# A change to a kernel

A Trainium2 kernel in Tile for eight cores. Each change is traced through the code before it is run; then its result is given, and at the end why.

## The inputs

From the reference program:

~~~python
kernel_name = 'mk_xattn_ffn_d1_seqx_r4_a3f61a'
~~~

The reference program's inputs, by name, type and shape, before any split over the cores:

~~~text
x: bfloat16 [2, 1024, 256]
ctx_1024: bfloat16 [2, 64, 256]
L0_xattn_Wq: bfloat16 [256, 16, 64]
L0_xattn_Wk: bfloat16 [256, 16, 64]
L0_xattn_Wv: bfloat16 [256, 16, 64]
L0_xattn_Wth1: bfloat16 [16, 16]
L0_xattn_Wth2: bfloat16 [16, 16]
L0_xattn_Wo: bfloat16 [16, 64, 256]
L0_ffn_centroids: bfloat16 [8, 256]
L0_ffn_ln_g: bfloat16 [256]
L0_ffn_ln_b: bfloat16 [256]
L0_ffn_w1: bfloat16 [8, 256, 1024]
L0_ffn_b1: bfloat16 [8, 1024]
L0_ffn_w2: bfloat16 [8, 1024, 256]
L0_ffn_b2: bfloat16 [8, 256]
~~~

## The kernel

This version passes the check below.

~~~python
import numpy as np
from concourse import mybir
F32 = mybir.dt.float32
BF = mybir.dt.bfloat16
ALU = mybir.AluOpType
ACT = mybir.ActivationFunctionType
AX = mybir.AxisListType
NE = 8
CAP = 256
NLEV = 4
EPS = 1e-5
EDGES = [-17.0, -5.0, -2.0, -1.0, -0.6, -0.3, 0.0, 0.3, 0.6, 0.9, 1.2, 1.5, 1.8, 2.2, 3.0, 6.0]
TOP = 17.0
SIG = 1.0 / 34.0
def const_table():
    p = np.arange(128)
    k = (p % 16).astype(np.float64)
    L = 0.5 + np.array(EDGES) * SIG
    W = np.diff(np.array(EDGES + [TOP])) * SIG
    dL = np.diff(L, prepend=0.0)
    dW = np.diff(W, prepend=0.0)
    cols = []
    sel = (k[:, None] == np.arange(16)[None, :]).astype(np.float64)
    cols.append(sel)
    selb = sel.copy()
    selb[:, 0] = 64.0
    cols.append(selb)
    cols.append(dW[None, :] * k[:, None] / 16.0 + dL[None, :])
    cols.append(np.tile(dW, (128, 1)))
    for lev in range(2, NLEV + 1):
        sc = 16.0 ** -(lev - 2)
        a = np.full((128, 16), sc / 16.0)
        f = -sc / 16.0 if lev == NLEV else -sc * 15.0 / 256.0
        a[:, 0] = k * f
        cols.append(a)
    cols.append(L[(p % 16)][:, None])
    cols.append(p[:, None] % 8 == np.arange(8)[None, :])
    return np.concatenate(cols, axis=1).astype(np.float32)
def input_shard_spec():
    return {
        "x": ("core_a", ("core_b", "hbm"), None),
        "ctx_1024": ("core_a", None, None),
    }
def kernel(tc, ins, outs):
    nc = tc.nc
    pe, act, dve, pool, sp = nc.tensor, nc.scalar, nc.vector, nc.gpsimd, nc.sync
    out = outs[0]
    GROUPS = [list(range(8))]
    with tc.sbuf_pool(name="sb", bufs=1) as sb:
        def T(shape, dt, name, tag=None, bufs=1):
            return sb.tile(shape, dt, name=name, tag=tag or name, bufs=bufs)
        tab = const_table()
        NT = tab.shape[1]
        tabd = nc.inline_tensor(tab)
        order = tc.manual_schedule()
        order.__enter__()
        warm = T([128, 256], BF, "warm")
        dve.memset(warm[:], 0.0)
        dum = T([128, 8], F32, "dum")
        xs = T([128, 2, 256], BF, "xs")
        ctx = T([64, 256], BF, "ctx")
        act.activation(out=dum[0:1, 0:1], in_=warm[0:1, 0:1], func=ACT.Exp)
        act.dma_start(out=xs[:], in_=ins["x"][0, :, :].rearrange("(s p) c -> p s c", p=128))
        wk = T([128, 2, 1024], BF, "wk")
        wq = T([128, 2, 1024], BF, "wq")
        wv = T([128, 2, 1024], BF, "wv")
        wo = T([128, 8, 256], BF, "wo")
        srcq = ins["L0_xattn_Wq"].rearrange("(t p) h d -> p t (h d)", p=128)
        srck = ins["L0_xattn_Wk"].rearrange("(t p) h d -> p t (h d)", p=128)
        srcv = ins["L0_xattn_Wv"].rearrange("(t p) h d -> p t (h d)", p=128)
        srco = ins["L0_xattn_Wo"].rearrange("(j a) d c -> (a d) j c", a=2)
        for hf in range(2):
            c = slice(hf * 512, hf * 512 + 512)
            sp.dma_start(out=wq[:, :, c], in_=srcq[:, :, c])
            if hf == 0:
                sp.dma_start(out=ctx[:], in_=ins["ctx_1024"][0, :, :])
            sp.dma_start(out=wk[:, :, c], in_=srck[:, :, c])
        th = T([16, 32], BF, "th")
        sp.dma_start(out=th[:, 0:16], in_=ins["L0_xattn_Wth1"][:, :])
        sp.dma_start(out=th[:, 16:32], in_=ins["L0_xattn_Wth2"][:, :])
        sp.dma_start(out=wv[:], in_=srcv)
        ct = T([128, NT], F32, "ct")
        sp.dma_start(out=ct[:], in_=tabd[:, :])
        sp.dma_start(out=wo[:], in_=srco)
        cen = T([8, 256], BF, "cen")
        sp.dma_start(out=cen[:], in_=ins["L0_ffn_centroids"][:, :])
        gB = T([8, 256], BF, "gB")
        sp.dma_start(out=gB[:], in_=ins["L0_ffn_ln_g"][:].partition_broadcast(8))
        rows = T([68, 128], BF, "rows")
        sp.dma_start(out=rows[0:64, :], in_=ins["L0_ffn_b1"].rearrange("e (m f) -> (e m) f", f=128))
        sp.dma_start(out=rows[64:66, :], in_=ins["L0_ffn_ln_g"].rearrange("(t p) -> t p", p=128))
        sp.dma_start(out=rows[66:68, :], in_=ins["L0_ffn_ln_b"].rearrange("(t p) -> t p", p=128))
        w1, w2 = [], []
        def load_expert(e):
            a = T([128, 2, 1024], BF, f"w1_{e}")
            d1 = sp.dma_start(out=a[:], in_=ins["L0_ffn_w1"][e, :, :].rearrange("(t p) f -> p t f", p=128))
            b = T([128, 8, 256], BF, f"w2_{e}")
            d2 = sp.dma_start(out=b[:], in_=ins["L0_ffn_w2"][e, :, :].rearrange("(m p) c -> p m c", p=128))
            w1.append(a)
            w2.append(b)
            return d1, d2
        load_expert(0)
        idf = T([128, 128], F32, "idf")
        pool.memset(idf[:], 0.0)
        pool.affine_select(out=idf[:], in_=idf[:], compare_op=ALU.not_equal, fill=1.0, base=0,
                           pattern=[[-1, 128]], channel_multiplier=1)
        idb = T([128, 128], BF, "idb")
        dve.tensor_copy(idb[:], idf[:])
        nidb = T([128, 128], BF, "nidb")
        dve.tensor_scalar(out=nidb[:], in0=idf[:], scalar1=-1.0, scalar2=None, op0=ALU.mult)
        epsT = T([128, 2], F32, "epsT")
        pool.memset(epsT[:, 0:1], EPS)
        pool.memset(epsT[:, 1:2], EPS * EPS)
        Tz = []
        for i in range(2):
            z = T([128, 16], F32, f"Tz{i}")
            pool.memset(z[:], 0.0)
            Tz.append(z)
        ones = T([1, 128], BF, "ones")
        pool.memset(ones[:], 1.0)
        mh = T([128, 2], F32, "mh")
        pool.memset(mh[:], -0.5)
        bd = T([128, 8, 16], F32, "bd")
        pool.memset(bd[:], 1.0)
        pool.affine_select(out=bd[:], in_=bd[:], compare_op=ALU.is_ge, fill=0.0, base=0,
                           pattern=[[-16, 8], [0, 16]], channel_multiplier=1)
        pool.affine_select(out=bd[:], in_=bd[:], compare_op=ALU.is_ge, fill=0.0, base=15,
                           pattern=[[16, 8], [0, 16]], channel_multiplier=-1)
        sel = ct[:, 0:16]
        dWt = ct[:, 48:64]
        Al = {lev: ct[:, 64 + 16 * (lev - 2):80 + 16 * (lev - 2)] for lev in range(2, NLEV + 1)}
        t1 = ct[:, NT - 9:NT - 8]
        j16 = T([128, 16], F32, "j16")
        selb = T([128, 16], BF, "selb")
        sel16 = T([128, 16], BF, "sel16")
        cg = T([8, 256], F32, "cg")
        with tc.psum_pool(name="psA", bufs=1) as psA:
            def G(shape, dt, name):
                return psA.tile(shape, dt, name=name, tag="g", bufs=3)
            def MM(shape, dt, name):
                return psA.tile(shape, dt, name=name, tag="m", bufs=2)
            wps = psA.tile([128, 256], F32, name="wps", tag="d", bufs=1)
            def fill(n):
                for _ in range(n):
                    pe.matmul(wps[:], lhsT=warm[:, 0:128], rhs=warm[:], start=True, stop=True)
            cx_ps = G([128, 2, 64], BF, "cx_ps")
            ctxT = T([128, 2, 64], BF, "ctxT")
            fill(11)
            def ctx_t():
                for t in range(2):
                    pe.transpose(cx_ps[:, t, :], ctx[:, t * 128:(t + 1) * 128], idb[0:64, 0:64])
                act.copy(ctxT[:], cx_ps[:])
            mv1 = T([128, 2, 2], F32, "mv1")
            r1 = T([128, 2], F32, "r1")
            st1 = T([128, 2, 6], F32, "st1")
            xn = T([128, 2, 256], BF, "xn")
            def x_stats():
                for s in range(2):
                    dve.bn_stats(out=st1[:, s, :], in_=xs[:, s, :])
                for s in range(2):
                    dve.bn_aggr(out=mv1[:, s, :], in_=st1[:, s, :])
                pool.tensor_scalar(out=r1[:], in0=mv1[:, :, 1], scalar1=EPS, scalar2=None, op0=ALU.add)
                pool.tensor_tensor(out=r1[:], in0=r1[:], in1=mh[:], op=ALU.pow)
            def x_norm():
                for s in range(2):
                    dve.tensor_scalar(out=xn[:, s, :], in0=xs[:, s, :], scalar1=mv1[:, s, 0:1], scalar2=r1[:, s:s + 1], op0=ALU.subtract, op1=ALU.mult)
            kT = T([128, 8, 64], BF, "kT")
            wqT = T([128, 8, 256], BF, "wqT")
            Pm = T([128, 2, 64, 16], BF, "Pm")
            xnT = T([128, 2, 256], BF, "xnT")
            P_ps = [MM([128, 2, 2, 4, 64], F32, f"P_ps{t}") for t in range(2)]
            def wq_half(hf):
                for q in range(2):
                    p = G([128, 2, 256], BF, f"wqT_ps{hf}{q}")
                    for jj in range(2):
                        for t in range(2):
                            j = hf * 4 + q * 2 + jj
                            pe.transpose(p[:, jj, t * 128:(t + 1) * 128], wq[:, t, j * 128:(j + 1) * 128], idb[:])
                    j0 = hf * 4 + q * 2
                    (act.copy if hf and not q else dve.tensor_copy)(wqT[:, j0:j0 + 2, :], p[:])
            def wk_half(hf):
                kp_ = G([128, 4, 64], F32, f"kT_ps{hf}")
                for jj in range(4):
                    j = hf * 4 + jj
                    for t in range(2):
                        pe.matmul(kp_[:, jj, :], lhsT=wk[:, t, j * 128:(j + 1) * 128], rhs=ctxT[:, t, :], start=(t == 0), stop=(t == 1))
                act.copy(kT[:, hf * 4:hf * 4 + 4, :], kp_[:])
            def p_half(hf):
                for t in range(2):
                    for jj in range(4):
                        j = hf * 4 + jj
                        for a in range(2):
                            pe.matmul(P_ps[t][:, a, hf, jj, :], lhsT=wqT[a * 64:a * 64 + 64, j, t * 128:(t + 1) * 128],
                                      rhs=kT[a * 64:a * 64 + 64, j, :], start=True, stop=True)
                for a in range(2):
                    for t in range(2):
                        (act.copy if t else dve.tensor_copy)(
                            Pm[:, t, :, hf * 8 + a:hf * 8 + 8:2].rearrange("p k j -> p j k"), P_ps[t][:, a, hf, :, :])
            rep = T([16, 2, 128], BF, "rep")
            pool.tensor_scalar(out=rep[:, 0, :].rearrange("p (k h) -> p k h", h=16), in0=idb[0:16, 0:16].unsqueeze(1).to_broadcast([16, 8, 16]),
                               scalar1=0.125, scalar2=None, op0=ALU.mult)
            x_stats()
            wq_half(0)
            ctx_t()
            fill(2)
            wk_half(0)
            x_norm()
            wq_half(1)
            wk_half(1)
            p_half(0)
            xnT_ps = G([128, 2, 256], BF, "xnT_ps")
            for s in range(2):
                for t in range(2):
                    pe.transpose(xnT_ps[:, t, s * 128:(s + 1) * 128], xn[:, s, t * 128:(t + 1) * 128], idb[:])
            p_half(1)
            act.copy(xnT[:], xnT_ps[:])
            pool.tensor_copy(rep[:, 1, :].rearrange("p (h k) -> p h k", k=8), th[:, 16:32].unsqueeze(2).to_broadcast([16, 16, 8]))
            mx_ps = G([128, 32], F32, "mx_ps")
            pe.matmul(mx_ps[:, 0:16], lhsT=rep[:, 0, :], rhs=th[:, 0:16], start=True, stop=True)
            pe.matmul(mx_ps[:, 16:32], lhsT=rep[:, 1, :], rhs=idb[0:16, 0:16], start=True, stop=True)
            wm1 = T([128, 8, 16], BF, "wm1")
            wm2 = T([128, 8, 16], BF, "wm2")
            mxs = T([128, 32], F32, "mxs")
            dve.tensor_copy(mxs[:], mx_ps[:])
            pool.tensor_tensor(out=wm1[:], in0=mxs[:, 0:16].unsqueeze(1).to_broadcast([128, 8, 16]), in1=bd[:], op=ALU.mult)
            pool.tensor_tensor(out=wm2[:], in0=mxs[:, 16:32].unsqueeze(1).to_broadcast([128, 8, 16]), in1=ct[:, NT - 8:NT].unsqueeze(2).to_broadcast([128, 8, 16]), op=ALU.mult)
            pool.tensor_copy(sel16[:], sel)
            pool.tensor_copy(selb[:], ct[:, 16:32])
            pool.tensor_tensor(out=cg[:], in0=cen[:], in1=gB[:], op=ALU.mult)
            vp = G([128, 8, 64], F32, "vT_ps")
            vT = T([128, 8, 64], BF, "vT")
            def v_half(hf):
                for j in range(hf * 4, hf * 4 + 4):
                    for t in range(2):
                        pe.matmul(vp[:, j, :], lhsT=wv[:, t, j * 128:(j + 1) * 128], rhs=ctxT[:, t, :], start=(t == 0), stop=(t == 1))
            v_half(0)
            v_half(1)
            act.copy(vT[:].rearrange("p j (b a) -> p j a b", a=8), vp[:].rearrange("p j (a b) -> p j a b", b=8))
            R2 = T([128, 8, 256], BF, "R2")
            rdr = nc.dram_tensor("rdr", [8, 128, 256], BF)
            Rm = T([128, 8, 256], BF, "Rm")
            def r_quarter(q):
                p = G([128, 2, 256], F32, f"R_ps{q}")
                for jj in range(2):
                    j = q * 2 + jj
                    for a in range(2):
                        pe.matmul(p[a * 64:a * 64 + 64, jj, :], lhsT=vT[a * 64:a * 64 + 64, j, :], rhs=wo[a * 64:a * 64 + 64, j, :], start=True, stop=True)
                (act.copy if q else dve.tensor_copy)(R2[:, q * 2:q * 2 + 2, :], p[:])
                sp.dma_start(out=rdr[q * 2:q * 2 + 2, :, :].rearrange("j p c -> p j c"), in_=R2[:, q * 2:q * 2 + 2, :])
            LT = T([128, 8, 256], BF, "LT")
            for kk in range(4):
                p = G([128, 2, 256], F32, f"LT_ps{kk}")
                for j in range(2):
                    kt = kk * 2 + j
                    for t in range(2):
                        pe.matmul(p[:, j, :], lhsT=Pm[:, t, kt * 8:(kt + 1) * 8, :], rhs=xnT[:, t, :], start=(t == 0), stop=(t == 1))
                (act.copy if kk % 2 else dve.tensor_copy)(LT[:, kk * 2:kk * 2 + 2, :], p[:])
            jc = T([8, 256], F32, "jc")
            ss = T([8, 1], F32, "ss")
            r_quarter(0)
            r_quarter(1)
            mp = [MM([128, 1024], F32, f"mix_ps{s}") for s in range(2)]
            for s in range(2):
                for kt in range(8):
                    pe.matmul(mp[s][:, kt * 128:(kt + 1) * 128], lhsT=LT[:, kt, s * 128:(s + 1) * 128], rhs=wm1[:],
                              start=(kt % 4 == 0), stop=True, skip_group_check=True)
                if s == 0:
                    r_quarter(2)
                    r_quarter(3)
            act.activation(out=jc[:], in_=cg[:], func=ACT.Square, accum_out=ss[:])
            for lo, hi in ((0, 4), (4, 6), (6, 8)):
                sp.dma_start(out=Rm[lo * 16:hi * 16, :, :], in_=rdr[lo:hi, :, :].rearrange("j (b t) c -> (j b) t c", t=8))
            b2r = T([1, 8, 256], BF, "b2r")
            sp.dma_start(out=b2r[:], in_=ins["L0_ffn_b2"][:, :].unsqueeze(0))
            load_expert(1)
            b2B = T([128, 8, 256], BF, "b2B")
            sp.dma_start(out=b2B[:], in_=ins["L0_ffn_b2"][:, :].partition_broadcast(128))
            load_expert(2)
            pool.tensor_scalar(out=ss[:], in0=ss[:], scalar1=1e-30, scalar2=None, op0=ALU.add)
            pool.tensor_tensor(out=ss[:], in0=ss[:], in1=mh[0:8, 0:1], op=ALU.pow)
            pool.tensor_scalar(out=cg[:], in0=cg[:], scalar1=ss[:], scalar2=SIG, op0=ALU.mult, op1=ALU.mult)
            cols = T([128, 68], F32, "cols")
            cTr = T([128, 2, 8, 16], F32, "cTr")
            E = []
            for s in range(2):
                mxv = T([128, 16], BF, f"mxv{s}")
                dve.tensor_reduce(out=mxv[:], in_=mp[s][:].rearrange("p (k i) -> p i k", i=16), axis=AX.X, op=ALU.max)
                for b in range(2):
                    pe.matmul(mp[s][:, b * 512:(b + 1) * 512], lhsT=nidb[:], rhs=mxv[:].unsqueeze(1).to_broadcast([128, 32, 16]),
                              start=False, stop=True, skip_group_check=True)
                Es = T([128, 1024], BF, f"E{s}")
                act.activation(out=Es[:], in_=mp[s][:], func=ACT.Exp)
                E.append(Es)
                fill(2 - s)
            pTs, yats, eTs, zps, zbp, zbs = [], [], [], [], [], []
            def e_t(s):
                eT_ps = G([128, 8, 128], BF, f"eT_ps{s}")
                for kt in range(8):
                    pe.transpose(eT_ps[:, kt, :], E[s][:, kt * 128:(kt + 1) * 128], idb[:])
                eT = T([128, 8, 128], BF, f"eT{s}")
                (act.copy if s else dve.tensor_copy)(eT[:], eT_ps[:])
                eTs.append(eT)
            def z_sum(s):
                z_ps = G([128, 16], F32, f"z_ps{s}")
                for kt in range(8):
                    pe.matmul(z_ps[:], lhsT=eTs[s][:, kt, :], rhs=sel16[:], start=(kt == 0), stop=(kt == 7))
                rz = T([128, 16], F32, f"rz{s}")
                dve.reciprocal(out=rz[:], in_=z_ps[:])
                rzr = T([128, 8, 16], BF, f"rzr{s}")
                (act.copy if s else dve.tensor_copy)(rzr[:], rz[:].unsqueeze(1).to_broadcast([128, 8, 16]))
                zps.append(rzr)
            def z_bc(s):
                zb = G([128, 128], F32, f"zb{s}")
                pe.matmul(zb[:], lhsT=zps[s][:].rearrange("p a b -> p (a b)"), rhs=idb[:], start=True, stop=True)
                zbt = T([128, 128], BF, f"zbs{s}")
                (act.copy if s else dve.tensor_copy)(zbt[:], zb[:])
                zbs.append(zbt)
            def p_t(s):
                zbt = zbs[s]
                pT = T([128, 8, 128], BF, f"pT{s}")
                dve.tensor_tensor(out=pT[:], in0=eTs[s][:], in1=zbt[:].unsqueeze(1).to_broadcast([128, 8, 128]), op=ALU.mult)
                pTs.append(pT)
            U = T([128, 8, 256], BF, "U")
            def u_quarter(q):
                p = G([128, 2, 256], F32, f"U_ps{q}")
                for jj in range(2):
                    pe.matmul(p[:, jj, :], lhsT=wm2[:], rhs=Rm[:, q * 2 + jj, :], start=True, stop=True)
                (dve.tensor_copy if q == 3 else act.copy)(U[:, q * 2:q * 2 + 2, :], p[:])
            e_t(0)
            fill(2)
            col_ps = G([128, 68], BF, "col_ps")
            pe.transpose(col_ps[:], rows[:], idb[0:68, 0:68])
            act.copy(cols[:], col_ps[:])
            cT_ps = G([128, 2, 8], F32, "cT_ps")
            for t in range(2):
                pe.transpose(cT_ps[:, t, :], cg[:, t * 128:(t + 1) * 128], idf[0:8, 0:8])
            for t in range(2):
                act.copy(cTr[:, t, :, :], cT_ps[:, t, :].unsqueeze(2).to_broadcast([128, 8, 16]))
            e_t(1)
            z_sum(0)
            fill(4)
            z_bc(0)
            u_quarter(0)
            z_sum(1)
            p_t(0)
            u_quarter(1)
            fill(2)
            z_bc(1)
            u_quarter(2)
            u_quarter(3)
            p_t(1)
            act.activation(out=dum[0:1, 2:3], in_=cols[0:1, 0:1], func=ACT.Sqrt, scale=0.0)
            nrm = T([128, 2, 256], F32, "nrm")
            mv2 = T([128, 2, 2], F32, "mv2")
            st2 = T([128, 2, 6], F32, "st2")
            r3 = T([128, 2], F32, "r3")
            r2 = T([128, 2], F32, "r2")
            x1 = T([128, 2, 256], F32, "x1")
            nT_ps = [G([128, 2, 128], F32, f"nT_ps{s}") for s in range(2)]
            for s in range(2):
                yat = MM([128, 256], F32, f"yat{s}")
                yats.append(yat)
                pe.matmul(yat[:], lhsT=idb[:], rhs=xs[:, s, :], start=True, stop=False)
                for kt in range(8):
                    pe.matmul(yat[:], lhsT=pTs[s][:, kt, :], rhs=U[:, kt, :], start=False, stop=(kt == 7))
            def bn(s):
                dve.bn_stats(out=st2[:, s, :], in_=yats[s][:])
            def ag(s):
                dve.bn_aggr(out=mv2[:, s, :], in_=st2[:, s, :])
                act.activation(out=r3[:, s:s + 1], in_=mv2[:, s, 1:2], func=ACT.Sqrt, bias=epsT[:, 1:2], scale=1.0 + EPS)
            def rc(s):
                dve.reciprocal(out=r3[:, s:s + 1], in_=r3[:, s:s + 1])
            def nm(s):
                dve.tensor_scalar(out=nrm[:, s, :], in0=yats[s][:], scalar1=mv2[:, s, 0:1], scalar2=r3[:, s:s + 1], op0=ALU.subtract, op1=ALU.mult)
                for t in range(2):
                    pe.transpose(nT_ps[s][:, t, :], nrm[:, s, t * 128:(t + 1) * 128], idf[:])
            nTf = T([128, 2, 256], F32, "nTf")
            nTb = T([128, 2, 256], BF, "nTb")
            S_ps = G([128, 256], F32, "S_ps")
            Sl = T([128, 256], F32, "Sl")
            def to_f(s):
                dve.tensor_copy(nTf[:, :, s * 128:(s + 1) * 128], nT_ps[s][:])
            def to_b(s, t, on_act):
                dst, src = nTb[:, t, s * 128:(s + 1) * 128], nT_ps[s][:, t, :]
                if on_act:
                    act.activation(out=dst, in_=src, func=ACT.Identity, scale=cols[:, 64 + t:65 + t], bias=cols[:, 66 + t:67 + t])
                else:
                    dve.tensor_scalar(out=dst, in0=src, scalar1=cols[:, 64 + t:65 + t], scalar2=cols[:, 66 + t:67 + t], op0=ALU.mult, op1=ALU.add)
            def score(s):
                for t in range(2):
                    pe.matmul(S_ps[:, s * 128:(s + 1) * 128], lhsT=cTr[:, t, :, :], rhs=nTf[:, t, s * 128:(s + 1) * 128], start=(t == 0), stop=(t == 1))
            bn(0)
            ag(0)
            bn(1)
            rc(0)
            ag(1)
            fill(5)
            nm(0)
            rc(1)
            nm(1)
            act.activation(out=dum[0:1, 3:4], in_=r3[0:1, 1:2], func=ACT.Gelu_apprx_tanh)
            to_f(0)
            to_b(0, 0, False)
            to_f(1)
            to_b(0, 1, False)
            score(0)
            for t in range(2):
                to_b(1, t, True)
            pool.tensor_scalar(out=r2[:], in0=mv2[:, :, 1], scalar1=EPS, scalar2=None, op0=ALU.add)
            pool.tensor_tensor(out=r2[:], in0=r2[:], in1=mh[:], op=ALU.pow)
            score(1)
            dve.tensor_scalar(out=Sl[:], in0=S_ps[:], scalar1=0.5, scalar2=None, op0=ALU.add)
            for s in range(2):
                act.copy(x1[:, s, :], yats[s][:])
            order.__exit__(None, None, None)
            Sfirst = T([128, 256], F32, "Sfirst")
            Srest = T([128, 7, 256], F32, "Srest")
            with tc.collective(replica_groups=GROUPS, shared_outs=[Sfirst[:], Srest[:]], sems=2) as cc:
                cc.remote_dma_broadcast_einops(Sfirst[:], Sl[0:16, :], remote_sem=cc.sems[0], repeat="R k f -> S (R k) f")
                cc.remote_dma_broadcast_einops(Srest[:], Sl[16:128, :], remote_sem=cc.sems[1], repeat="R (e k) f -> S (R k) e f", sizes={"k": 16, "e": 7})
                cc.wait_inc(cc.sems[0], 16, acquire=[Sfirst[:]])
                cc.wait_inc(cc.sems[1], 16, acquire=[Srest[:]])
        acc = T([128, 2, 256], F32, "acc")
        for s in range(2):
            pool.tensor_scalar(out=acc[:, s, :], in0=x1[:, s, :], scalar1=mv2[:, s, 0:1], scalar2=r2[:, s:s + 1], op0=ALU.subtract, op1=ALU.mult)
        pool.tensor_tensor(out=acc[:], in0=acc[:], in1=x1[:], op=ALU.add)
        with tc.psum_pool(name="psB", bufs=1, reuse_waits="tile") as psB:
            def hold(later, earlier):
                tc.add_manual_dep(later.ins, earlier.ins.name,
                                  mybir.DependencyInfo(mybir.DependencyClass.Sync, mybir.DependencyReason.DATA), reason="weights behind scores")
            am = [None] * NE
            un = [None] * NE
            hTs, yps, ysb = {}, {}, {}
            def h_units(e, m):
                p = psB.tile([128, 256], F32, name=f"h_ps{e}_{m}", tag="h", bufs=4)
                for t in range(2):
                    pe.matmul(p[:], lhsT=w1[e][:, t, m * 128:(m + 1) * 128], rhs=nTb[:, t, :], start=(t == 0), stop=(t == 1))
                    if t == 0:
                        yield
                act.activation(out=hTs[e][:, m, :], in_=p[:], func=ACT.Gelu_apprx_tanh, bias=cols[:, e * 8 + m:e * 8 + m + 1])
                yield
            def y_units(e):
                if e == 7:
                    yp = [psB.tile([128, 256], F32, name=f"y_ps7_{s}", tag=("y", "y7")[s], bufs=(2, 1)[s]) for s in range(2)]
                    yps[e] = [t[:] for t in yp]
                else:
                    yp = psB.tile([128, 2, 256], F32, name=f"y_ps{e}", tag="y", bufs=2)
                    yps[e] = [yp[:, s, :] for s in range(2)]
                for s in range(2):
                    if e == 7:
                        pe.matmul(yps[e][s], lhsT=ones[:], rhs=b2r[:, e, :], start=True, stop=False)
                    for m in range(8):
                        pe.matmul(yps[e][s], lhsT=hTs[e][:, m, s * 128:(s + 1) * 128], rhs=w2[e][:, m, :], start=(m == 0 and e < 7), stop=(m == 7))
                        if m < 7 or s == 0:
                            yield
                if e < 7:
                    ysb[e] = T([128, 2, 256], BF, f"ysb{e}")
                    act.copy(ysb[e][:], yp[:])
                if e < 7:
                    pool.tensor_tensor(out=ysb[e][:], in0=ysb[e][:], in1=b2B[:, e, :].unsqueeze(1).to_broadcast([128, 2, 256]), op=ALU.add)
                yield
            def combine(e):
                ym = T([128, 2, 256], F32, f"ym{e}", tag="ym", bufs=2)
                for s in range(2):
                    pool.tensor_scalar(out=ym[:, s, :], in0=ysb[e][:, s, :], scalar1=am[e][:, s:s + 1], scalar2=1.0, op0=ALU.mult, op1=ALU.mult)
                pool.tensor_tensor(out=acc[:], in0=acc[:], in1=ym[:], op=ALU.add)
            def stream():
                prev = None
                for e in range(NE):
                    hTs[e] = T([128, 8, 256], BF, f"hT{e}", tag="hT", bufs=2)
                    for m in range(8):
                        yield from h_units(e, m)
                        if prev is not None:
                            for _ in range(2):
                                next(prev)
                                yield
                    prev = y_units(e)
                yield from prev
            units = stream()
            done = [0]
            def ffn(n):
                for _ in range(n):
                    if next(units, "end") == "end":
                        return
                    done[0] += 1
            manual = tc.manual_schedule(engines={mybir.EngineType.PE})
            manual.__enter__()
            ffn(14)
            jl = T([128, 256], BF, "jl")
            M = Sfirst[:]
            pend = []
            for e in range(NE - 1):
                if e > 0:
                    Mn = T([128, 256], F32, f"M{e}", tag="M", bufs=2)
                    dve.scalar_tensor_tensor(out=Mn[:], in0=M, scalar=thr, in1=Srest[:, e - 1, :], op0=ALU.is_ge, op1=ALU.max)
                    M = Mn[:]
                tcur = t1
                wid = T([128, 1], F32, f"wid{e}")
                tgt = float(CAP * (e + 1))
                for l in range(1, NLEV + 1):
                    part = T([128, 1], BF, f"part{e}_{l}")
                    with nc.allow_low_precision(reason="counts up to 256 are exact in bf16"):
                        cnt = dve.tensor_scalar(out=jl[:], in0=M, scalar1=tcur, scalar2=None, op0=ALU.is_ge, op1=ALU.add, accum_out=part[:])
                    if e == 0 and l == 1:
                        for ee in range(3, NE):
                            for d in load_expert(ee):
                                hold(d, cnt)
                    cp = psB.tile([128, 16], F32, name=f"cnt{e}_{l}", tag="cnt", bufs=1)
                    pe.matmul(cp[:], lhsT=part[:].to_broadcast([128, 128]), rhs=selb[:], start=True, stop=True)
                    if l == 1:
                        wl = ct[:, 32:48]
                    else:
                        wlt = T([128, 16], F32, f"wl{e}_{l}", tag="wl", bufs=2)
                        wl = wlt[:]
                        dve.scalar_tensor_tensor(out=wl, in0=Al[l], scalar=wid[:], in1=Tz[l % 2][:], op0=ALU.mult, op1=ALU.add)
                    if l == NLEV:
                        th_e = T([128, 1], F32, f"thr{e}")
                        dst = th_e[:]
                    else:
                        dst = Tz[(l + 1) % 2][:, 0:1]
                    dve.scalar_tensor_tensor(out=j16[:], in0=cp[:], scalar=tgt, in1=wl, op0=ALU.is_ge, op1=ALU.mult, accum_out=dst)
                    if l == 1:
                        dve.scalar_tensor_tensor(out=j16[:], in0=cp[:], scalar=tgt, in1=dWt, op0=ALU.is_ge, op1=ALU.mult, accum_out=wid[:])
                    tcur = dst
                    ffn(7 if l == 2 or e >= 5 else 8)
                    if e == 0 and l == 2:
                        so_ps = psB.tile([128, 2, 128], F32, name="so_ps", tag="y7", bufs=1)
                        for s in range(2):
                            pe.transpose(so_ps[:, s, :], Sl[:, s * 128:(s + 1) * 128], idf[:])
                        so = T([128, 2, 8], F32, "so")
                        act.copy(so[:], so_ps[:, :, 0::16])
                thr = th_e[:]
                ffn(4)
                eng = pool if e < NE - 2 else dve
                ge = T([128, 2], F32, f"ge{e}")
                eng.tensor_scalar(out=ge[:], in0=so[:, :, e], scalar1=thr, scalar2=None, op0=ALU.is_ge)
                un[e] = T([128, 2], F32, f"un{e}")
                if e == 0:
                    am[e] = ge
                    eng.tensor_scalar(out=un[e][:], in0=ge[:], scalar1=-1.0, scalar2=1.0, op0=ALU.mult, op1=ALU.add)
                else:
                    am[e] = T([128, 2], F32, f"am{e}")
                    eng.tensor_tensor(out=am[e][:], in0=ge[:], in1=un[e - 1][:], op=ALU.mult)
                    eng.tensor_tensor(out=un[e][:], in0=un[e - 1][:], in1=am[e][:], op=ALU.subtract)
                pend.append(e)
                while pend and pend[0] < 6 and pend[0] in ysb:
                    combine(pend.pop(0))
            ffn(1000)
            manual.__exit__(None, None, None)
            for e in pend:
                if e < 6:
                    combine(e)
            acc6 = T([128, 2, 256], F32, "acc6")
            for s in range(2):
                dve.scalar_tensor_tensor(out=acc6[:, s, :], in0=ysb[6][:, s, :], scalar=am[6][:, s:s + 1], in1=acc[:, s, :], op0=ALU.mult, op1=ALU.add)
            fin = []
            every = []
            for s in range(2):
                f = T([128, 256], BF, f"fin{s}")
                dve.scalar_tensor_tensor(out=f[:], in0=yps[7][s], scalar=un[6][:, s:s + 1], in1=acc6[:, s, :], op0=ALU.mult, op1=ALU.add)
                fin.append(f)
                every.append(T([128, 8, 256], BF, f"every{s}"))
            ov = out[:, :, :].flatten_outer_dims().rearrange("(r s p) c -> s p r c", r=8, p=128)
            with tc.collective(replica_groups=GROUPS, shared_outs=[every[0][:], every[1][:]], sems=2) as cc:
                for s in range(2):
                    cc.remote_dma_broadcast_einops(every[s][:], fin[s][:], remote_sem=cc.sems[s], repeat="R p f -> S p R f")
                for s in range(2):
                    cc.wait_inc(cc.sems[s], 16, acquire=[every[s][:]])
            for s in range(2):
                sp.dma_start(out=ov[s], in_=every[s][:])
~~~

## The check

Each version is built for the chip and then run in the instruction-level simulator with its race detector on. The run must end, and the outputs must be finite and agree with the reference within bounds. A version can fail by a data race, a semaphore race, a deadlock, NaN or inf, wrong values, a read of memory that it has not written, or a refusal by the build. The simulator fills memory that was never written with NaN and refuses most reads of bytes that still belong to an earlier tile. Tile gives a tile its slot at its first write; tiles of one tag take their slots in the order in which the code first writes them, while other ready work may be reordered; a deadlock over slots is found when the kernel is built.

## Change 1, to the kernel above

~~~diff
--- before.py
+++ after.py
@@ -168,7 +168,7 @@
             wqT = T([128, 8, 256], BF, "wqT")
             Pm = T([128, 2, 64, 16], BF, "Pm")
             xnT = T([128, 2, 256], BF, "xnT")
-            P_ps = [MM([128, 2, 2, 4, 64], F32, f"P_ps{t}") for t in range(2)]
+            P_ps = [MM([128, 2, 2, 4, 64], F32, f"P_ps{hf}") for hf in range(2)]
             def wq_half(hf):
                 for q in range(2):
                     p = G([128, 2, 256], BF, f"wqT_ps{hf}{q}")
@@ -186,16 +186,16 @@
                         pe.matmul(kp_[:, jj, :], lhsT=wk[:, t, j * 128:(j + 1) * 128], rhs=ctxT[:, t, :], start=(t == 0), stop=(t == 1))
                 act.copy(kT[:, hf * 4:hf * 4 + 4, :], kp_[:])
             def p_half(hf):
-                for t in range(2):
+                for ph in range(2):
                     for jj in range(4):
                         j = hf * 4 + jj
                         for a in range(2):
-                            pe.matmul(P_ps[t][:, a, hf, jj, :], lhsT=wqT[a * 64:a * 64 + 64, j, t * 128:(t + 1) * 128],
+                            t = ph ^ a
+                            pe.matmul(P_ps[hf][:, t, a, jj, :], lhsT=wqT[a * 64:a * 64 + 64, j, t * 128:(t + 1) * 128],
                                       rhs=kT[a * 64:a * 64 + 64, j, :], start=True, stop=True)
-                for a in range(2):
-                    for t in range(2):
-                        (act.copy if t else dve.tensor_copy)(
-                            Pm[:, t, :, hf * 8 + a:hf * 8 + 8:2].rearrange("p k j -> p j k"), P_ps[t][:, a, hf, :, :])
+                for t in range(2):
+                    (act.copy if t else dve.tensor_copy)(
+                        Pm[:, t, :, hf * 8:hf * 8 + 8].rearrange("p k (j a) -> p a j k", a=2), P_ps[hf][:, t, :, :, :])
             rep = T([16, 2, 128], BF, "rep")
             pool.tensor_scalar(out=rep[:, 0, :].rearrange("p (k h) -> p k h", h=16), in0=idb[0:16, 0:16].unsqueeze(1).to_broadcast([16, 8, 16]),
                                scalar1=0.125, scalar2=None, op0=ALU.mult)
@@ -208,12 +208,13 @@
             wq_half(1)
             wk_half(1)
             p_half(0)
-            xnT_ps = G([128, 2, 256], BF, "xnT_ps")
-            for s in range(2):
-                for t in range(2):
-                    pe.transpose(xnT_ps[:, t, s * 128:(s + 1) * 128], xn[:, s, t * 128:(t + 1) * 128], idb[:])
+            xnT_ps = [G([128, 256], BF, f"xnT_ps{t}") for t in range(2)]
+            for t in range(2):
+                for s in range(2):
+                    pe.transpose(xnT_ps[t][:, s * 128:(s + 1) * 128], xn[:, s, t * 128:(t + 1) * 128], idb[:])
             p_half(1)
-            act.copy(xnT[:], xnT_ps[:])
+            for t in range(2):
+                (act.copy if t else dve.tensor_copy)(xnT[:, t, :], xnT_ps[t][:])
             pool.tensor_copy(rep[:, 1, :].rearrange("p (h k) -> p h k", k=8), th[:, 16:32].unsqueeze(2).to_broadcast([16, 16, 8]))
             mx_ps = G([128, 32], F32, "mx_ps")
             pe.matmul(mx_ps[:, 0:16], lhsT=rep[:, 0, :], rhs=th[:, 0:16], start=True, stop=True)
@@ -291,7 +292,7 @@
                 Es = T([128, 1024], BF, f"E{s}")
                 act.activation(out=Es[:], in_=mp[s][:], func=ACT.Exp)
                 E.append(Es)
-                fill(2 - s)
+                fill(2 - 2 * s)
             pTs, yats, eTs, zps, zbp, zbs = [], [], [], [], [], []
             def e_t(s):
                 eT_ps = G([128, 8, 128], BF, f"eT_ps{s}")
@@ -307,13 +308,13 @@
                 rz = T([128, 16], F32, f"rz{s}")
                 dve.reciprocal(out=rz[:], in_=z_ps[:])
                 rzr = T([128, 8, 16], BF, f"rzr{s}")
-                (act.copy if s else dve.tensor_copy)(rzr[:], rz[:].unsqueeze(1).to_broadcast([128, 8, 16]))
+                dve.tensor_copy(rzr[:], rz[:].unsqueeze(1).to_broadcast([128, 8, 16]))
                 zps.append(rzr)
             def z_bc(s):
                 zb = G([128, 128], F32, f"zb{s}")
                 pe.matmul(zb[:], lhsT=zps[s][:].rearrange("p a b -> p (a b)"), rhs=idb[:], start=True, stop=True)
                 zbt = T([128, 128], BF, f"zbs{s}")
-                (act.copy if s else dve.tensor_copy)(zbt[:], zb[:])
+                dve.tensor_copy(zbt[:], zb[:])
                 zbs.append(zbt)
             def p_t(s):
                 zbt = zbs[s]
@@ -325,7 +326,7 @@
                 p = G([128, 2, 256], F32, f"U_ps{q}")
                 for jj in range(2):
                     pe.matmul(p[:, jj, :], lhsT=wm2[:], rhs=Rm[:, q * 2 + jj, :], start=True, stop=True)
-                (dve.tensor_copy if q == 3 else act.copy)(U[:, q * 2:q * 2 + 2, :], p[:])
+                act.copy(U[:, q * 2:q * 2 + 2, :], p[:])
             e_t(0)
             fill(2)
             col_ps = G([128, 68], BF, "col_ps")
@@ -340,11 +341,10 @@
             z_sum(0)
             fill(4)
             z_bc(0)
+            z_sum(1)
             u_quarter(0)
-            z_sum(1)
             p_t(0)
             u_quarter(1)
-            fill(2)
             z_bc(1)
             u_quarter(2)
             u_quarter(3)
@@ -356,32 +356,35 @@
             r3 = T([128, 2], F32, "r3")
             r2 = T([128, 2], F32, "r2")
             x1 = T([128, 2, 256], F32, "x1")
-            nT_ps = [G([128, 2, 128], F32, f"nT_ps{s}") for s in range(2)]
-            for s in range(2):
-                yat = MM([128, 256], F32, f"yat{s}")
+            nT0 = G([128, 2, 128], F32, "nT_ps0")
+            nT_ps = [[nT0[:, t, :] for t in range(2)], []]
+            for s in range(2):
+                yt = MM([128, 1024], F32, f"yat{s}")
+                yat = yt[:, 0:256]
                 yats.append(yat)
-                pe.matmul(yat[:], lhsT=idb[:], rhs=xs[:, s, :], start=True, stop=False)
+                nT_ps[1].append(yt[:, 512:640])
+                pe.matmul(yat, lhsT=idb[:], rhs=xs[:, s, :], start=True, stop=False)
                 for kt in range(8):
-                    pe.matmul(yat[:], lhsT=pTs[s][:, kt, :], rhs=U[:, kt, :], start=False, stop=(kt == 7))
+                    pe.matmul(yat, lhsT=pTs[s][:, kt, :], rhs=U[:, kt, :], start=False, stop=(kt == 7))
             def bn(s):
-                dve.bn_stats(out=st2[:, s, :], in_=yats[s][:])
+                dve.bn_stats(out=st2[:, s, :], in_=yats[s])
             def ag(s):
                 dve.bn_aggr(out=mv2[:, s, :], in_=st2[:, s, :])
                 act.activation(out=r3[:, s:s + 1], in_=mv2[:, s, 1:2], func=ACT.Sqrt, bias=epsT[:, 1:2], scale=1.0 + EPS)
             def rc(s):
                 dve.reciprocal(out=r3[:, s:s + 1], in_=r3[:, s:s + 1])
             def nm(s):
-                dve.tensor_scalar(out=nrm[:, s, :], in0=yats[s][:], scalar1=mv2[:, s, 0:1], scalar2=r3[:, s:s + 1], op0=ALU.subtract, op1=ALU.mult)
+                dve.tensor_scalar(out=nrm[:, s, :], in0=yats[s], scalar1=mv2[:, s, 0:1], scalar2=r3[:, s:s + 1], op0=ALU.subtract, op1=ALU.mult)
                 for t in range(2):
-                    pe.transpose(nT_ps[s][:, t, :], nrm[:, s, t * 128:(t + 1) * 128], idf[:])
+                    pe.transpose(nT_ps[s][t], nrm[:, s, t * 128:(t + 1) * 128], idf[:])
             nTf = T([128, 2, 256], F32, "nTf")
             nTb = T([128, 2, 256], BF, "nTb")
             S_ps = G([128, 256], F32, "S_ps")
             Sl = T([128, 256], F32, "Sl")
-            def to_f(s):
-                dve.tensor_copy(nTf[:, :, s * 128:(s + 1) * 128], nT_ps[s][:])
-            def to_b(s, t, on_act):
-                dst, src = nTb[:, t, s * 128:(s + 1) * 128], nT_ps[s][:, t, :]
+            def to_f(s, t, on_act=False):
+                (act.copy if on_act else dve.tensor_copy)(nTf[:, t, s * 128:(s + 1) * 128], nT_ps[s][t])
+            def to_b(s, t, on_act=False):
+                dst, src = nTb[:, t, s * 128:(s + 1) * 128], nT_ps[s][t]
                 if on_act:
                     act.activation(out=dst, in_=src, func=ACT.Identity, scale=cols[:, 64 + t:65 + t], bias=cols[:, 66 + t:67 + t])
                 else:
@@ -399,19 +402,20 @@
             rc(1)
             nm(1)
             act.activation(out=dum[0:1, 3:4], in_=r3[0:1, 1:2], func=ACT.Gelu_apprx_tanh)
-            to_f(0)
-            to_b(0, 0, False)
-            to_f(1)
-            to_b(0, 1, False)
+            dve.tensor_copy(nTf[:, :, 0:128], nT0[:])
+            to_b(0, 0)
             score(0)
             for t in range(2):
-                to_b(1, t, True)
+                to_f(1, t, t == 1)
+            for t in range(2):
+                to_b(1, t, t == 1)
+            to_b(0, 1, True)
             pool.tensor_scalar(out=r2[:], in0=mv2[:, :, 1], scalar1=EPS, scalar2=None, op0=ALU.add)
             pool.tensor_tensor(out=r2[:], in0=r2[:], in1=mh[:], op=ALU.pow)
             score(1)
             dve.tensor_scalar(out=Sl[:], in0=S_ps[:], scalar1=0.5, scalar2=None, op0=ALU.add)
             for s in range(2):
-                act.copy(x1[:, s, :], yats[s][:])
+                act.copy(x1[:, s, :], yats[s])
             order.__exit__(None, None, None)
             Sfirst = T([128, 256], F32, "Sfirst")
             Srest = T([128, 7, 256], F32, "Srest")
~~~

### Trace

1. Hunks in order.
 - `P_ps` tiles are renamed by `hf`. Tag "m", shape [128,2,2,4,64] F32 is unchanged.
 - `p_half`: the loop becomes `ph`, with `t = ph ^ a`, and the target becomes `P_ps[hf][:, t, a, jj, :]`. The four evacuations become two, with 4-D patterns.
 - `xnT_ps`: one tag "g" tile becomes two, evacuated by DVE and ACT.
 - `fill(2 - 2 * s)` replaces `fill(2 - s)`.
 - `rzr` and `zbt` copies all move to DVE; all U copies move to ACT.
 - `z_sum(1)` moves ahead of `u_quarter(0)`; one `fill(2)` is removed.
 - `yat` tiles grow to [128,1024]. `nT_ps[1]` becomes columns 512:640 of each `yat` tile.
 - `to_f`, `to_b` and the order of calls change; the x1 copy reads `yats[s]` as a view.

2. Do the P tiles still fit in PSUM? One tile holds 2·2·4·64·4 = 4096 B, two banks. Tag "m" takes 2·2 = 4 banks, "g" takes 3 and "d" takes 1, for 8 in all. The widened `yat` is 1024·4 = 4096 B, equal to `mix_ps`, so the tag maximum stays put. The new `xnT_ps` tiles are 512 B, one bank each. It fits.

3. Which bank does each P matmul hit? Dim 1 strides 2·4·64 = 512 floats, exactly one bank. Before, dim 1 was `a`, so bank 0 received only lhsT/rhs from partitions 0:64 and bank 1 only from 64:128. Now dim 1 is `t`, and each bank receives both values of `a`. Trips for hf=0:
 - ph=0, jj=0: a=0 gives t=0, bank 0; a=1 gives t=1, bank 1.
 - ph=0, jj=3: a=0 to bank 0; a=1 to bank 1.
 - ph=1, jj=0: a=0 gives t=1, bank 1; a=1 gives t=0, bank 0.
 - ph=1, jj=3: a=0 to bank 1; a=1 to bank 0.
 
 Operand `wqT[a * 64:a * 64 + 64, ...]` has K=64 and starts at partition 0 or 64, so `a` is the row tile. Output partitions are 0:128 for both, hence the same four quadrants.

4. Can two row tiles write one bank at once? Within a pair (same ph, jj) the XOR keeps the banks apart. At the seam, the eighth matmul (ph=0, jj=3, a=1) writes bank 1 from row tile 64, and the ninth (ph=1, jj=0, a=0) writes bank 1 from row tile 0. They are neighbouring matmuls on the PE queue and no other matmul stands between them.

 The ninth shares its row group with the seventh, not with the eighth. The Trainium skill's TensorE page says matmuls in different row groups run concurrently, with starts about 4 ns apart. The seventh and eighth therefore run together; the ninth can begin when row tile 0 is free, while the eighth is still writing or draining.

5. Does anything order the eighth and ninth? Both are PE instructions on one tile. Tile gives two TensorE instructions in one bank queue order only, and that is stated as insufficient across row tiles. The line `for ph in range(2):` inserts no wait. The ninth's operands, `wqT` j=0 and `kT` j=0, were already waited for by the first matmul. No semaphore waits on the eighth's completion either, since nothing reads `P_ps` before the copies after the loops.

 The Trainium skill's PSUM page says different row tiles may not access one bank at the same time and software must synchronise them. It reports error 1004 at four or more fp32 columns, and here N is 64. The tenth (a=1, bank 0) against the seventh (a=0, bank 0) is a milder form of the same seam. The pattern recurs in `p_half(1)` on `P_ps[1]`. This is an unordered bank conflict.

6. Do the other row-tiled matmuls share it? `r_quarter` writes partitions `a * 64:a * 64 + 64`, which are distinct quadrants per row tile, so its banks do not collide by quadrant. The conflict belongs to the P rewrite.

7. Is the Pm layout right? The old slice `hf * 8 + a:hf * 8 + 8:2` puts (a, j) at hf·8 + a + 2j. The new `(j a)` with a=2 puts it at hf·8 + 2j + a, the same column. The view "p a j k" has free dims 2,4,64, matching `P_ps[hf][:, t]` as a, jj, k. Three free dims plus the partition is a legal pattern. Values agree.

8. Do the "g" slots wait in a circle? First-write order is wqT00, wqT01, cx, kT0, wqT10, wqT11, kT1, xnT0, xnT1, mx, vp, on three slots. The two xnT tiles take the wqT10 and wqT11 slots, whose copies come before `p_half(0)` in the code and need only earlier work. mx takes kT1's slot, freed by its ACT copy, on which `p_half(1)` depends anyway. vp waits for the DVE copy of xnT0, which needs only earlier PE work. No cycle.

9. Does moving `z_sum(1)` stall? The order is now eT0, col, cT, eT1, z0, zb0, z1, U0, U1, zb1, U2, U3, nT0, S. z1 takes eT1's slot, freed by the ACT copy that makes `eTs[1]`, its own operand. zb1 needs `rzr1`, on DVE before pT0. U1 takes zb0's slot, freed by the DVE `zbt` copy ahead of `z_sum(1)`'s reciprocal. Nothing points backwards.

10. Do nT_ps[1] writes hurt `yat`? Column 512 begins the tile's second bank; yat lies in columns 0:256 of the first. The transposes write only their own columns and their flag clearing changes bits, not data, so the later x1 read `yats[s]` is intact. Every nT read follows its own transpose: `to_f(1, t, ...)` and `to_b(1, t, ...)` come after `nm(1)`. nTf s=0 is written in both t by `dve.tensor_copy(nTf[:, :, 0:128], nT0[:])` before `score(0)`; s=1 before `score(1)`. nTb's four blocks (0,0), (1,0), (1,1), (0,1) are all written. `fill(0)` runs zero trips.

11. Weighing. The slots, layouts and normalisation rewrite hold. The seam between ph=0 and ph=1 puts two row tiles into one bank with only queue order between them, and this occurs on every schedule, early in the kernel. A race detector that follows PSUM banks should report it first. The remaining doubt is whether the simulator treats PE program order as sufficient there. The forecast is a data race of the PSUM bank kind.

Verdict before the run: it fails with a data race (chance of passing: 33 in 100).

### Result

The version failed with a data race.

~~~text
concourse.bass_interp.WorkerRaceCondition: Worker process crashed during simulation: 1 (exit code 1), 2 (exit code 1), 3 (exit code 1), 4 (exit code 1), 5 (exit code 1), 6 (exit code 1), 7 (exit code 1), 8 (exit code 1)
Worker 1 raised bass_rust.PsumBankConflict: PSUM bank conflict (core 0): PE WRITE(P_ps0_188) and the earlier PE WRITE(P_ps0_188) both use PSUM bank 5, partitions 0-31, and nothing orders them: the earlier instruction is PE instruction #110 and engine PE is only synchronized with PE instructions through #62. PSUM collision: two Tensor Engine matmuls from different row tiles (stationary operands at SBUF partitions 64 and 0, tiling mode 64x128) write the same PSUM bank quadrant (partitions 0-127 and 0-127) without ordering. The PE array runs different row tiles of one tiling mode concurrently; on [cut]
Prior Instruction I-256 :  PE Matmult out=[dt.float32@P_ps0_188_set+960:[[1024, 128], [1, 64]]] in=[dt.bfloat16@kT_184_set+32960:[[512, 64], [1, 64]], dt.bfloat16@wqT_185_set+131968:[[2048, 64], [1, 128]]] start_tensor_calc=True stop_tensor_calc=True tile_size=(64, 128) tile_position=(64, 0) ldweights=False  layer=timed_kernel
Current Instruction I-257 :  PE Matmult out=[dt.float32@P_ps0_188_set+512:[[1024, 128], [1, 64]]] in=[dt.bfloat16@kT_184_set:[[512, 64], [1, 64]], dt.bfloat16@wqT_185_set+128:[[2048, 64], [1, 128]]] start_tensor_calc=True stop_tensor_calc=True tile_size=(64, 128) tile_position=(0, 0) ldweights=False  layer=timed_kernel
Prior Instruction Traceback:
File "kernel.py", line 210, in kernel
p_half(0)
File "kernel.py", line 194, in p_half
pe.matmul(P_ps[hf][:, t, a, jj, :], lhsT=wqT[a * 64:a * 64 + 64, j, t * 128:(t + 1) * 128],
~~~

## Why change 1 failed

Another version passed the same check. Against the failing version (the hunks that bear on the fault; 6 others are left out):

~~~diff
--- before.py
+++ after.py
@@ -186,19 +181,19 @@
                         pe.matmul(kp_[:, jj, :], lhsT=wk[:, t, j * 128:(j + 1) * 128], rhs=ctxT[:, t, :], start=(t == 0), stop=(t == 1))
                 act.copy(kT[:, hf * 4:hf * 4 + 4, :], kp_[:])
             def p_half(hf):
-                for ph in range(2):
+                for t in range(2):
                     for jj in range(4):
                         j = hf * 4 + jj
                         for a in range(2):
-                            t = ph ^ a
-                            pe.matmul(P_ps[hf][:, t, a, jj, :], lhsT=wqT[a * 64:a * 64 + 64, j, t * 128:(t + 1) * 128],
+                            pe.matmul(P_ps[hf][:, a, t, jj, :], lhsT=wqT[a * 64:a * 64 + 64, j, t * 128:(t + 1) * 128],
                                       rhs=kT[a * 64:a * 64 + 64, j, :], start=True, stop=True)
-                for t in range(2):
-                    (act.copy if t else dve.tensor_copy)(
-                        Pm[:, t, :, hf * 8:hf * 8 + 8].rearrange("p k (j a) -> p a j k", a=2), P_ps[hf][:, t, :, :, :])
+                for a in range(2):
+                    (act.copy if a else dve.tensor_copy)(
+                        Pm[a][:, :, :, hf * 4:hf * 4 + 4].rearrange("p t k j -> p t j k"), P_ps[hf][:, a, :, :, :])
             rep = T([16, 2, 128], BF, "rep")
-            pool.tensor_scalar(out=rep[:, 0, :].rearrange("p (k h) -> p k h", h=16), in0=idb[0:16, 0:16].unsqueeze(1).to_broadcast([16, 8, 16]),
-                               scalar1=0.125, scalar2=None, op0=ALU.mult)
+            for a in range(2):
+                pool.tensor_scalar(out=rep[:, 0, a * 64:a * 64 + 64].rearrange("p (k h) -> p k h", h=8),
+                                   in0=idb[0:16, a:16:2].unsqueeze(1).to_broadcast([16, 8, 8]), scalar1=0.125, scalar2=None, op0=ALU.mult)
             x_stats()
             wq_half(0)
             ctx_t()
~~~

The message names I-256 and I-257, both in `p_half(0)`. Dim 1 of `P_ps[hf]` strides 2·4·64 = 512 floats, one bank, and the change indexed it by `t` instead of `a`.

I-256 writes offset 960 = 512 + 256 + 3·64, so t=1, a=1, jj=3, with operands at partition 64. I-257 writes offset 512, so t=1, a=0, jj=0, with operands at partition 0. They are the last matmul of ph=0 and the first of ph=1. `t = ph ^ a` separates the banks inside a pair and swaps them at that seam. Both outputs span partitions 0-127, and only PE queue order lies between them.

The deciding rule is in the PSUM skill page and in the message: different row tiles of one tiling mode may not write one bank quadrant without ordering.

In the passing kernel `P_ps[t][:, a, hf, jj, :]` gave each bank one row tile. The hunk printed above restores that with `P_ps[hf][:, a, t, jj, :]`, so bank equals `a` and the evacuations go per `a`. This cures the conflict rather than hiding it.

A chip would be harmed too: the skill page measured error 1004 for such writes at four or more fp32 columns, and these have 64. This kernel was not run on a chip.

The trace in hindsight. Steps 3 to 5 decided it. Step 3's bank table matches the printed offsets 960 and 512, and step 4's "eighth" and "ninth" are exactly I-256 and I-257. The result settles the doubt left in step 11: the detector does not accept PE program order between row tiles of one tiling mode in one bank quadrant. The milder seam on bank 0, named in step 5, and the repeat in `p_half(1)` were not reached by the run; both arise from the same indexing, which the passing version no longer has.

To carry over. When a change reorders the dims of a PSUM tile fed by matmuls with K below 128, list bank and operand start partition for every consecutive matmul, loop seams included, and check that two row tiles of one tiling mode never meet in one bank quadrant with only queue order between them.
